# A change to a kernel

A Trainium2 kernel in raw Bass. Each change is traced through the code before it is run; then its result is given, and at the end why.

## The inputs

From the reference program:

~~~python
kernel_name = 'mk_decoder_preln_d1_seqx_r8_90e990'
~~~

The reference program's inputs, by name, type and shape:

~~~text
x: float32 [1, 1024, 128]
ctx_1024: float32 [1, 6404, 128]
L0_attn_down_w: float32 [128, 64]
L0_attn_down_b: float32 [64]
L0_attn_up_w: float32 [64, 128]
L0_attn_up_b: float32 [128]
L0_attn_norm1_w: float32 [64]
L0_attn_norm2_w: float32 [128]
L0_attn_qkv1_w: float32 [32, 96]
L0_attn_qkv1_b: float32 [96]
L0_attn_proj1_w: float32 [32, 32]
L0_attn_proj1_b: float32 [32]
L0_attn_rpb1: float32 [19, 8]
L0_attn_qkv2_w: float32 [32, 96]
L0_attn_qkv2_b: float32 [96]
L0_attn_proj2_w: float32 [32, 32]
L0_attn_proj2_b: float32 [32]
L0_attn_rpb2: float32 [39, 8]
L0_attn_ffn_w1: float32 [128, 256]
L0_attn_ffn_b1: float32 [256]
L0_attn_ffn_w2: float32 [256, 128]
L0_attn_ffn_b2: float32 [128]
L0_xattn_Wq: float32 [128, 128]
L0_ffn_router_w: float32 [128, 8]
L0_ffn_router_b: float32 [8]
L0_ffn_sw1: float32 [128, 256]
L0_ffn_sb1: float32 [256]
L0_ffn_sw2: float32 [256, 128]
L0_ffn_sb2: float32 [128]
L0_ffn_rw1: float32 [8, 128, 256]
L0_ffn_rb1: float32 [8, 256]
L0_ffn_rw2: float32 [8, 256, 128]
L0_ffn_rb2: float32 [8, 128]
~~~

## The kernel

This version passes the check below. Parts that the changes do not touch are left out, as marked.

~~~python
from contextlib import ExitStack
import concourse.bass as bass
from concourse import mybir
F32 = mybir.dt.float32
F32R = mybir.dt.float32r
BF16 = mybir.dt.bfloat16
ALU = mybir.AluOpType
ACT = mybir.ActivationFunctionType
AX = mybir.AxisListType
P = 128
T = 1024
D = 128
NT = T // P
HALVES = 2
TH = NT // HALVES
CH = T // HALVES
DI = 64
C = DI // 2
HD = 4
HID = 256
NC = HID // P
# ... lines 22 to 24 left out
QKV = 3 * C
DEEP = 3
# ... lines 27 to 33 left out
BRANCHES = (dict(w=10, groups=2, windows=(52, 51)), dict(w=20, groups=4, windows=(27, 25)))
for _b in BRANCHES:
    _b["shift"] = _b["w"] // 2
    _b["slots"] = P // _b["groups"]
    _b["nh"] = 8 // _b["groups"]
    _b["cols"] = 3 * HD * _b["nh"]
    _b["chunks"] = -(-_b["w"] // 4)
    _b["first"] = (_b["shift"], _b["shift"] - _b["windows"][0] * _b["w"])
FRONT = -(-max(_b["windows"][0] * _b["w"] - _b["shift"] for _b in BRANCHES) // P)
PARTS = (slice(0, FRONT), slice(FRONT, NT))
BIAS_AT = (BRANCHES[1]["w"] * BRANCHES[1]["nh"] * BRANCHES[1]["w"], 0)
BIAS_SEL = BIAS_AT[0] + BRANCHES[0]["w"] * BRANCHES[0]["nh"] * BRANCHES[0]["w"]
BIAS_COLS = BIAS_SEL + 2 * P
BIAS_LOW, BIAS_MASK, BIAS_ROWS = 32, 64, 65
XCOLS = 640
MARGIN = BRANCHES[1]["shift"]
V_N2, V_B1, V_UPB, V_PB, V_N1, V_EB1 = 0, 1, 3, 4, 5, 7
NV = V_EB1 + EX * NC
R_DB, R_B2, R_RB = 0, DI, DI + D
NR = R_RB + E
K_ROWS = 0
K_COLS = K_ROWS + NR
NK = K_COLS + NV
L_FOLD = 0
L_CAUSAL = L_FOLD + 96
L_ROUTER = L_CAUSAL + P
L_TRI = L_ROUTER + E
L_FFN1 = L_TRI + E * E
L_FFN2 = L_FFN1 + HID
NL = L_FFN2 + HID
def spread(ap, axis, n):
    ap = ap.unsqueeze(axis)
    shape = list(ap.shape)
    shape[axis] = n
    return ap.broadcast_to(shape)
def decoder_layer(nc, x, x_cols, ctx, first, consts, proj_up, up_w, qkv_w, bias, late, moe_w1, moe_w2,
                  moe_b2, out):
    with ExitStack() as stack:
        def sb(name, shape, dt=F32):
            return stack.enter_context(nc.sbuf_tensor(name, shape, dt))
        def sem(name):
            return stack.enter_context(nc.semaphore(name))
        gate_rows = nc.dram_tensor("gate_rows", (EX, T), F32).ap()
        ps = stack.enter_context(nc.psum_tensor("ps", [P, 8, 512], F32))
        x_sb = sb("x_sb", [P, NT, D])
        first_sb = sb("first_sb", [P, DI + P + P])
        down_sb, ident = first_sb[:, 0:DI + P], first_sb[:, DI + P:DI + 2 * P]
        consts_sb = sb("consts_sb", [P, NK])
        rows_sb = consts_sb[:, K_ROWS:K_COLS]
        cols_sb = consts_sb[:, K_COLS:NK]
        late_sb = sb("late_sb", [P, NL])
        fold_sb = late_sb[:, L_FOLD:L_CAUSAL]
        causal_sb = late_sb[:, L_CAUSAL:L_ROUTER]
        router_sb = late_sb[:, L_ROUTER:L_TRI]
        tri_sb = late_sb[:, L_TRI:L_FFN1]
        ffn_w1_sb = late_sb[:, L_FFN1:L_FFN2]
        ffn_w2_sb = late_sb[:, L_FFN2:NL].rearrange("p (c n) -> p c n", c=NC)
        proj_up_sb = sb("proj_up_sb", [C, 2, 2, D])
# ... lines 92 to 98 stand in the diff
        zeros16 = sb("zeros16", [P, 512], BF16)
        ident16 = sb("ident16", [P, P], BF16)
        causal16 = sb("causal16", [P, P], BF16)
        minus_half = sb("minus_half", [P, NT])
        downc = sb("downc", [P, DI])
        pu = [sb(f"pu{b['w']}", [P, 4, D]) for b in BRANCHES]
        out_bias = sb("out_bias", [P, 1])
        st = sb("st", [P, NT, 6])
        mv = sb("mv", [P, NT, 2])
        rstd0 = sb("rstd0", [P, NT])
        xn = sb("xn", [P, NT, D])
        xs = sb("xs", [P, NT, D])
        ss = sb("ss", [P, NT])
        rstd1 = sb("rstd1", [P, NT])
        half_ident = sb("half_ident", [P, P])
        stat = [sb(f"stat{b['w']}", [P, 2, b["w"] * b["nh"]]) for b in BRANCHES]
        vn = [sb(f"vn{b['w']}", [P, b["w"] * b["nh"] * HD]) for b in BRANCHES]
        ox = [sb(f"ox{b['w']}", [P, 4 * b["chunks"], C]) for b in BRANCHES]
        ot = [sb(f"ot{b['w']}", [P, b["chunks"] * b["slots"]]) for b in BRANCHES]
        xcT = sb("xcT", [P, 1100])
        xp = [sb(f"xp_{h}", [P, TH, D]) for h in range(2)]
        ss2 = [sb(f"ss2_{h}", [P, TH]) for h in range(2)]
        rstd2 = [sb(f"rstd2_{h}", [P, TH]) for h in range(2)]
        ffn_hids = sb("ffn_hids", [P, 2, NC, CH])
        ffn_hid = [ffn_hids[:, h] for h in range(2)]
        gates_late = ffn_hids[:].rearrange("p a c n -> p (a c) n")
        bias_sb = ffn_hids[0:BIAS_ROWS].rearrange("p a c n -> p (a c n)")[:, 0:BIAS_COLS]
        hid = sb("hid", [P, DEEP, NC, CH])
        x1 = [sb(f"x1_{h}", [P, TH, D]) for h in range(2)]
        st2 = [sb(f"st2_{h}", [P, TH, 6]) for h in range(2)]
        mv2 = [sb(f"mv2_{h}", [P, TH, 2]) for h in range(2)]
        rstd3 = [sb(f"rstd3_{h}", [P, TH]) for h in range(2)]
        xl = [sb(f"xl_{h}", [P, TH, D]) for h in range(2)]
        x1T = [sb(f"x1T_{h}", [P, CH]) for h in range(2)]
        kT = sb("kT", [P, T])
        gT = sb("gT", [P, T])
        v_sb = sb("v_sb", [P, NT, D])
        pr = sb("pr", [P, 2, T])
        prT = sb("prT", [P, 2, T])
        nmx = sb("nmx", [P, NT])
        den = sb("den", [P, NT])
        rden = sb("rden", [P, NT])
        xfT = [sb(f"xfT_{h}", [P, CH]) for h in range(2)]
        mv3 = sb("mv3", [P, NT, 2])
        rstd4 = sb("rstd4", [P, NT])
        lg = [sb(f"lg_{h}", [P, TH, E]) for h in range(2)]
        lmx = [sb(f"lmx_{h}", [P, TH]) for h in range(2)]
        lsum = [sb(f"lsum_{h}", [P, TH]) for h in range(2)]
        gt = [sb(f"gt_{h}", [P, TH, E * E]) for h in range(2)]
        eq = [sb(f"eq_{h}", [P, TH, E * E]) for h in range(2)]
        wts = [sb(f"wts_{h}", [P, TH, ROWS]) for h in range(2)]
        wts_hi = [sb(f"wts_hi_{h}", [P, TH, EX], F32R) for h in range(2)]
        wT = sb("wT", [EX, CH])
        w_parts = sb("w_parts", [ROWS, CH], F32R)
        acc = sb("acc", [P, NT, D])
        x2 = [acc[:, h * TH:(h + 1) * TH, :] for h in range(2)]
        xT_sb = acc[:].rearrange("p t d -> p (t d)")
# ... lines 156 to 163 stand in the diff
            def under(name, shape, dt=F32):
                return early.enter_context(nc.sbuf_tensor(name, shape, dt))
            moe_w1_sb = under("moe_w1_sb", [P, EX, HID])
            prod = [under(f"prod{b['w']}", [P, HD + 1, n]) for b, n in zip(BRANCHES, elems)]
            qkv = [[under(f"qkv{b['w']}_{h}", [P, 3 * HD, b["w"], b["nh"]]) for h in range(2)] for b in BRANCHES]
            moe_w2_sb = under("moe_w2_sb", [P, EX, NC, D])
            bias_parts = under("bias_parts", [BIAS_ROWS, BIAS_COLS], F32R)
            xi = under("xi", [P, NT, DI])
            xi2 = under("xi2", [P, NT, DI])
            hT, sq = [None] * HALVES, [None] * HALVES
            for h in range(HALVES):
                hT[h] = under(f"hT_{h}", [P, CH])
                sq[h] = under(f"sq_{h}", [P, TH, D])
        sc = [prod[b][:, HD, :] for b in range(2)]
        w2_lo = sb("w2_lo", [P, EX, NC, D], F32R)
        gates = sb("gates", [P, E, CH])
        high = sb("high", [P, DEEP * NC, CH], F32R)
        low = sb("low", [P, DEEP * NC, CH], F32R)
        w2_hi = sb("w2_hi", [P, EX, NC, D], F32R)
        sb("between", [P, 160])
        xf_hi, xf_lo = [None] * HALVES, [None] * HALVES
        for h in range(HALVES):
            xf_hi[h] = sb(f"xf_hi_{h}", [P, CH], F32R)
            xf_lo[h] = sb(f"xf_lo_{h}", [P, CH], F32R)
        ld_down = sem("ld_down")
        ld_x = [sem("ld_x_0"), sem("ld_x_1")]
        ld_xT = [sem("ld_xT_0"), sem("ld_xT_1")]
        ld_vec = sem("ld_vec")
        ld_proj = sem("ld_proj")
        ld_ctx = sem("ld_ctx")
        ld_qkvw = sem("ld_qkvw")
        ld_bias = sem("ld_bias")
        ld_late = sem("ld_late")
        ld_w1 = sem("ld_w1")
        ld_moe = sem("ld_moe")
        ld_b2 = sem("ld_b2")
        gates_stored = sem("gates_stored")
        ld_gate = [[sem(f"ld_gate_{h}_{e}") for e in range(E)] for h in range(HALVES)]
        stored = sem("stored")
        dve_step = sem("dve_step")
        pool_step = sem("pool_step")
# ... lines 205 to 210 stand in the diff
        w2_high_ready = sem("w2_high_ready")
        w2_low_ready = sem("w2_low_ready")
        xf_high_ready = sem("xf_high_ready")
        xf_low_ready = sem("xf_low_ready")
        bias_high = sem("bias_high")
        bias_ready = sem("bias_ready")
        wqc_ps = sem("wqc_ps")
        wqc_ready = sem("wqc_ready")
        setup_ps = sem("setup_ps")
        downc_ready = sem("downc_ready")
        pu_ready = sem("pu_ready")
        out_bias_ready = sem("out_bias_ready")
        stats0 = sem("stats0")
        rstd0_ready = sem("rstd0_ready")
        xi_ps = sem("xi_ps")
        xi_taken = sem("xi_taken")
        ss_ready = sem("ss_ready")
        rstd1_ready = sem("rstd1_ready")
        xin_ready = sem("xin_ready")
        xn_ready = sem("xn_ready")
        win_ps = [sem("win10_ps"), sem("win20_ps")]
        win_ready = [[sem(f"win{b['w']}_ready_{h}") for h in range(HALVES)] for b in BRANCHES]
        qkv_ps = [sem("qkv10_ps"), sem("qkv20_ps")]
        qkv_act = [sem("qkv10_act"), sem("qkv20_act")]
        half_ready = sem("half_ready")
        qk_ready = [sem("qk10_ready"), sem("qk20_ready")]
        qk_ps = [sem("qk10_ps"), sem("qk20_ps")]
        wv_ready = [sem("wv10_ready"), sem("wv20_ready")]
        va_ready = [sem("va10_ready"), sem("va20_ready")]
        wv_ps = [sem("wv10_ps"), sem("wv20_ps")]
        sc_ready = [sem("sc10_ready"), sem("sc20_ready")]
        exp_ready = [sem("exp10_ready"), sem("exp20_ready")]
        vn_ready = [sem("vn10_ready"), sem("vn20_ready")]
        ox_ready = [sem("ox10_ready"), sem("ox20_ready")]
        ot_ps = [sem("ot10_ps"), sem("ot20_ps")]
        ot_ready = [sem("ot10_ready"), sem("ot20_ready")]
        xc_ps = [sem("xc10_ps"), sem("xc20_ps")]
        xc20_ready = sem("xc20_ready")
        xc_ready = sem("xc_ready")
        xc_tok_ps = sem("xc_tok_ps")
        xp_ready = sem("xp_ready")
        xs_begun = sem("xs_begun")
        xs_ready = sem("xs_ready")
        ss2_ready = sem("ss2_ready")
        rstd2_ready = sem("rstd2_ready")
        h_ready = sem("h_ready")
        hT_ps = sem("hT_ps")
        hT_ready = sem("hT_ready")
        ffn_h_ps = sem("ffn_h_ps")
        ffn_h_ready = sem("ffn_h_ready")
        ffn_ps = sem("ffn_ps")
        x1_ready = sem("x1_ready")
        stats2 = sem("stats2")
        rstd3_ready = sem("rstd3_ready")
        x1T_ps = sem("x1T_ps")
        x1T_ready = sem("x1T_ready")
        k_ps = sem("k_ps")
        k_ready = sem("k_ready")
# ... lines 269 to 311 left out
        def window_out(b, h):
            return ps[:, 4 * h + 1 - b, 0:(HD + 1) * BRANCHES[b]["w"] * BRANCHES[b]["nh"]]
        def qk_parts(b, h):
            return 2 if (b, h) in PAIRED else HD
        def qk_count(b, h):
            return sum(1 if (b, u) in PAIRED else HD for u in range(h))
# ... lines 318 to 323 left out
        def hidden_at(q):
            n = q % (DEEP * NC)
            return hid[:, n // NC, n % NC, :]
# ... lines 327 to 367 left out
        def score_at(t, a):
            if t < TH:
                return (t % 2) * 512
            if t % 2 == 0:
                return (4 + a) * 512
            return 6 * 512 if a == 0 else 6 * 512 - P * (t - 3)
        def score_cols(t):
            n = P * (t + 1)
            at = min(score_at(t, a) for a in range(t // 4 + 1))
            return ps[:].rearrange("p b n -> p (b n)")[:, at:at + n]
        def key_at(t, k):
            if t < TH or t % 2 == 0:
                return k * P
            return (k - 4) * P if k >= 4 else (k + t - 3) * P
        def parts_before(t):
            return sum(len(pT_parts(u)) for u in range(t))
        @block.sync
        def _(sp):
            for n, part in enumerate(PARTS):
                cols = slice(part.start * P, part.stop * P)
                sp.dma_start(x_sb[:, part, :], x[:, part, :]).then_inc(ld_x[n], 16)
                sp.dma_start(xT_sb[:, cols], x_cols[:, cols]).then_inc(ld_xT[n], 16)
            sp.dma_start(consts_sb[:], consts).then_inc(ld_vec, 16)
            sp.dma_start(ctx_sb, ctx).then_inc(ld_ctx, 16)
            sp.dma_start(bias_sb, bias).then_inc(ld_bias, 16)
            sp.dma_start(moe_w1_sb[:], moe_w1).then_inc(ld_w1, 16)
            sp.dma_start(late_sb[:], late).then_inc(ld_late, 16)
            sp.dma_start(moe_w2_sb[:], moe_w2).then_inc(ld_moe, 16)
            sp.dma_start(moe_b2_sb[:], moe_b2).then_inc(ld_b2, 16)
            for h in range(HALVES):
                sp.wait_ge(wT_ready, h + 1)
                sp.dma_start(gate_rows[:, h * CH:(h + 1) * CH], wT[:]).then_inc(gates_stored, 16)
                sp.wait_ge(gates_stored, 16 * (h + 1))
                if h == 0:
                    sp.wait_ge(wv_ps[0], HALVES)
                    sp.wait_ge(wv_ps[1], HALVES)
                else:
                    sp.wait_ge(ffn_ps, NT)
                for e in range(1, EX):
                    if h and e > E // 2:
                        sp.wait_ge(gated, gated_count(0, e - E // 2))
                    sp.dma_start(gate(h, e), gate_rows[e:e + 1, h * CH:(h + 1) * CH].broadcast_to([P, CH])).then_inc(ld_gate[h][e - 1], 16)
            out_v = out.rearrange("o (t p) d -> (o p) t d", p=P)
            for h in range(HALVES):
                for t in range(TH):
                    sp.wait_ge(x3_ready, h * TH + t + 1)
                    sp.dma_start(out_v[:, h * TH + t, :], acc[:, h * TH + t, :]).then_inc(stored, 16)
            sp.wait_ge(stored, 16 * NT)
        @block.gpsimd
        def _(pool):
            steps = [0]
            def step(ins):
                steps[0] += 1
                ins.then_inc(pool_step, 1)
            def settle():
                pool.wait_ge(pool_step, steps[0])
            pool.memset(zeros16[:], 0.0).then_inc(zeros_clear, 1)
            step(pool.memset(minus_half[:], -0.5))
# ... lines 426 to 431 stand in the diff
                pool.tensor_tensor(dst, dst, minus_half[:, 0:dst.shape[1]], ALU.pow).then_inc(ready, count)
            def rstd0_pow(n):
                pool.wait_ge(stats0, PARTS[n].stop)
                rstd(rstd0[:, PARTS[n]], mv[:, PARTS[n], 1], 1.0, 1e-5, rstd0_ready)
            def xn_tiles():
                pool.wait_ge(rstd0_ready, 2)
                for t in range(NT):
                    pool.tensor_scalar(xn[:, t, :], x_sb[:, t, :], mv[:, t, 0:1], rstd0[:, t:t + 1],
                                       ALU.subtract, ALU.mult).then_inc(xn_ready, 1)
            def rstd1_pow(n):
                pool.wait_ge(ss_ready, n + 1)
                rstd(rstd1[:, PARTS[n]], ss[:, PARTS[n]], 1.0 / DI, 1e-6, rstd1_ready)
            def clear():
                pool.memset(ox[1][:], 0.0).then_inc(cleared, 1)
                pool.memset(ox[0][:], 0.0).then_inc(cleared, 1)
                for h in range(HALVES):
                    pool.memset(wts[h][:], 1.0).then_inc(cleared, 1)
            def narrow():
                pool.wait_ge(ld_down, 16)
                pool.tensor_copy(ident16[:], ident).then_inc(casts, 1)
                pool.wait_ge(ld_late, 16)
                pool.tensor_copy(causal16[:], causal_sb).then_inc(casts, 1)
            def rstd2_pow(h, k):
                a, z = PIECES[h][k]
                pool.wait_ge(ss2_ready, h * TH + z)
                rstd(rstd2[h][:, a:z], ss2[h][:, a:z], 1.0 / D, 1e-6, rstd2_ready, z - a)
            def xs_add(h, k):
                a, z = PIECES[h][k]
                hs = slice(h * TH + a, h * TH + z)
                pool.wait_ge(xp_ready, h * TH + z)
                pool.wait_ge(xs_begun, 1)
                pool.tensor_tensor(xs[:, hs, :], xs[:, hs, :], xp[h][:, a:z, :], ALU.add).then_inc(xs_ready, z - a)
            def rstd3_pow(h, k):
                a, z = PIECES[h][k]
                pool.wait_ge(stats2, h * TH + z)
                rstd(rstd3[h][:, a:z], mv2[h][:, a:z, 1], 1.0, 1e-5, rstd3_ready, z - a)
# ... lines 468 to 473 stand in the diff
            rstd1_pow(1)
            xn_tiles()
            clear()
            rstd2_pow(0, 0)
            rstd2_pow(0, 1)
            xs_add(0, 0)
            narrow()
            xs_add(0, 1)
            rstd3_pow(0, 0)
            rstd3_pow(0, 1)
            rstd4_pow(0)
            rstd4_pow(1)
            rstd4_pow(2)
            rstd4_pow(3)
            xs_add(1, 0)
            rstd2_pow(1, 0)
            rstd3_pow(1, 0)
            rstd4_pow(4)
            rstd4_pow(5)
            rstd4_pow(6)
            rstd4_pow(7)
        def window_part(b, h):
            a, z = BRANCHES[b]["first"]
            cut = BRANCHES[b]["windows"][0] * BRANCHES[b]["w"] - a
            src = ps[0:C, 2 + 2 * b:4 + 2 * b, :].rearrange("p a n -> p (a n)")
            if h == 0:
                return winT[b][0:C, a:a + cut], src[:, 0:cut]
            return winT[b][0:C, XCOLS + z + cut:XCOLS + z + T], src[:, cut:T]
        @block.scalar
        def _(act):
            act.dma_start(first_sb[:], first).then_inc(ld_down, 16)
            act.dma_start(qkvw_sb[:], qkv_w).then_inc(ld_qkvw, 16)
            act.dma_start(proj_up_sb[:], proj_up).then_inc(ld_proj, 16)
            act.dma_start(upb_sb[:], up_w).then_inc(ld_proj, 16)
            def downc_copy():
                act.wait_ge(setup_ps, 1)
                act.activation(downc[:], ps[:, 7, 0:DI], ACT.Copy).then_inc(downc_ready, 1)
            def wqc_copy():
                act.wait_ge(wqc_ps, 1)
                act.activation(wqc, ps[:, 7, DI:DI + P], ACT.Copy).then_inc(wqc_ready, 1)
            def half_copy():
                act.wait_ge(ld_down, 16)
                act.activation(half_ident[:], ident, ACT.Copy, scale=0.5).then_inc(half_ready, 1)
            def bias_split():
                act.wait_ge(ld_bias, 16)
                act.activation(bias_parts[:], bias_sb, ACT.Copy).then_inc(bias_high, 1)
            def window_cols(b, h):
                act.wait_ge(win_ps[b], h + 1)
                act.wait_ge(win_clear, 4)
                act.wait_ge(ld_vec, 16)
                dst, src = window_part(b, h)
                act.activation(dst, src, ACT.Copy, scale=cols_sb[0:C, V_N1 + b:V_N1 + b + 1]).then_inc(win_ready[b][h], 1)
            def qkv_copy(b, h):
                br = BRANCHES[b]
                act.wait_ge(qkv_ps[b], h + 1)
                src = ps[:, qkv_bank(b, h), 0:br["w"] * br["cols"]]
                src = src.rearrange("p (i c h) -> p c i h", i=br["w"], c=3 * HD)
# ... lines 531 to 541 left out
            def pu_copy():
                act.wait_ge(setup_ps, 2)
                act.wait_ge(cleared, 2)
# ... lines 545 to 557 left out
            def ox_copy(b, h):
                br = BRANCHES[b]
                w, n = br["w"], br["nh"] * HD
                act.wait_ge(vn_ready[b], h + 1)
                act.wait_ge(cleared, 4)
                if h:
                    act.wait_ge(ot_ps[b], h)
                for g in range(br["groups"]):
# ... lines 566 to 614 left out
            def pT_copy(t):
                for n, (engine, a, z) in enumerate(pT_parts(t)):
                    if engine == "act":
# ... lines 618 to 620 left out
                        else:
                            act.wait_ge(qkv_ps[1], HALVES)
                        act.activation(prT[:, t % 2, a * P:z * P], ps[:, pT_bank(t, n), 0:(z - a) * P],
# ... lines 624 to 653 left out
            def w2_high():
                act.wait_ge(ld_moe, 16)
                act.wait_ge(qk_ps[0], HALVES)
                act.wait_ge(qk_ps[1], HALVES)
                act.activation(w2_hi[:], moe_w2_sb[:], ACT.Copy).then_inc(w2_high_ready, 1)
            def moe_gelu(h, e, c):
# ... lines 660 to 663 left out
                else:
                    act.wait_ge(qkv_ps[0], HALVES)
# ... lines 666 to 668 left out
            def moe_high(h, e, c):
# ... lines 670 to 676 left out
                else:
                    act.wait_ge(wv_ps[0], HALVES)
                    act.wait_ge(wv_ps[1], HALVES)
# ... lines 680 to 789 left out
            w_split(1)
            moe_high(0, 6, 1)
            moe_high(0, 7, 0)
            moe_high(0, 7, 1)
            moe_high(0, 8, 0)
            moe_high(0, 8, 1)
            moe_high(1, 0, 0)
            moe_gelu(1, 0, 1)
            moe_high(1, 0, 1)
            moe_gelu(1, 1, 0)
            moe_gelu(1, 1, 1)
            moe_gelu(1, 2, 0)
            moe_high(1, 1, 0)
            moe_high(1, 1, 1)
            moe_high(1, 2, 0)
            moe_gelu(1, 2, 1)
            moe_gelu(1, 3, 0)
            moe_gelu(1, 3, 1)
            moe_gelu(1, 4, 0)
            moe_high(1, 2, 1)
            moe_gelu(1, 4, 1)
            moe_high(1, 3, 0)
            moe_high(1, 3, 1)
            y_copy(0, 0, 4)
            moe_high(1, 4, 0)
            moe_gelu(1, 5, 0)
            moe_gelu(1, 5, 1)
            moe_gelu(1, 6, 0)
            moe_gelu(1, 6, 1)
            moe_high(1, 4, 1)
            moe_high(1, 5, 0)
            moe_high(1, 5, 1)
            moe_high(1, 6, 0)
            moe_high(1, 6, 1)
            moe_gelu(1, 7, 0)
            moe_gelu(1, 7, 1)
            moe_gelu(1, 8, 0)
            moe_high(1, 7, 0)
            moe_gelu(1, 8, 1)
            moe_high(1, 7, 1)
            moe_high(1, 8, 0)
            moe_high(1, 8, 1)
            y_copy(1, 0, 1)
            y_copy(1, 1, 2)
            y_copy(1, 2, 3)
            y_copy(1, 3, 4)
        @block.vector
        def _(dve):
            steps = [0]
            def step(ins):
                steps[0] += 1
                ins.then_inc(dve_step, 1)
            def settle():
                dve.wait_ge(dve_step, steps[0])
            def win_margins(b):
                a, z = BRANCHES[b]["first"]
                cut = BRANCHES[b]["windows"][0] * BRANCHES[b]["w"] - a
# ... lines 847 to 853 stand in the diff
                for t in range(part.start, part.stop):
                    step(dve.bn_stats(st[:, t, :], x_sb[:, t, :]))
                settle()
                for t in range(part.start, part.stop):
                    dve.bn_aggr(mv[:, t, :], st[:, t, :]).then_inc(stats0, 1)
            def xi_squares(n):
                part = PARTS[n]
                tiles = part.stop - part.start
                dve.wait_ge(rstd0_ready, n + 1)
                dve.wait_ge(xi_ps, n + 1)
                dve.wait_ge(ld_vec, 16)
                dve.tensor_tensor(xi[:, part, :], ps[:, 1 - n, 0:tiles * DI].rearrange("p (t n) -> p t n", t=tiles),
                                  spread(rstd0[:, part], 2, DI), ALU.mult).then_inc(xi_taken, 1)
                dve.wait_ge(xi_taken, n + 1)
                step(dve.tensor_tensor(xi[:, part, :], xi[:, part, :], spread(rows_sb[:, R_DB:R_DB + DI], 1, tiles),
                                       ALU.add))
                settle()
                step(dve.tensor_tensor(xi2[:, part, :], xi[:, part, :], xi[:, part, :], ALU.mult))
                settle()
                dve.tensor_reduce(ss[:, part], xi2[:, part, :], AX.X, ALU.add).then_inc(ss_ready, 1)
            def xi_norm(n):
                part = PARTS[n]
                dve.wait_ge(ss_ready, n + 1)
                dve.wait_ge(rstd1_ready, n + 1)
                dve.tensor_tensor(xi2[:, part, :], xi[:, part, :], spread(rstd1[:, part], 2, DI),
                                  ALU.mult).then_inc(xin_ready, 1)
            def window_cols20():
                dve.wait_ge(win_clear, 4)
                dve.wait_ge(win_ps[1], 1)
                dst, src = window_part(1, 0)
                dve.tensor_scalar(dst, src, cols_sb[0:C, V_N1 + 1:V_N1 + 2], None, ALU.mult).then_inc(win_ready[1][0], 1)
            def bias_low():
                dve.wait_ge(bias_high, 1)
                low = slice(BIAS_LOW, BIAS_MASK)
                dve.tensor_tensor(bias_parts[low, 0:BIAS_SEL], bias_sb[low, 0:BIAS_SEL],
                                  bias_parts[low, 0:BIAS_SEL].bitcast(F32), ALU.subtract).then_inc(bias_ready, 1)
            def xs_begin():
                dve.wait_ge(ld_vec, 16)
                for n in range(2):
                    dve.wait_ge(ld_x[n], 16)
                dve.tensor_tensor(xs[:], x_sb[:], spread(rows_sb[:, R_B2:R_B2 + D], 1, NT),
                                  ALU.add).then_inc(xs_begun, 1)
            def w1_low(a):
                dve.wait_ge(w1_high_ready, 1)
                n = EX // W1_CUTS
                e = slice(a * n, (a + 1) * n)
                dve.tensor_tensor(w1_lo[:, e], moe_w1_sb[:, e], w1_hi[:, e].bitcast(F32),
                                  ALU.subtract).then_inc(w1_low_ready, 1)
            SHAPE = "p (j i h) -> p j i h"
            def window_product(b, h, d):
                br = BRANCHES[b]
                w, nh = br["w"], br["nh"]
                dve.wait_ge(qkv_act[b], h + 1)
                if h:
                    dve.wait_ge(wv_ps[b], h)
                q = qkv[b][h][:, d]
                k = qkv[b][h][:, HD + d]
                product = dve.tensor_tensor(prod[b][:, d, :].rearrange(SHAPE, i=w, h=nh),
                                            spread(q, 1, w), spread(k, 2, w), ALU.mult)
                if qk_parts(b, h) == HD:
# ... lines 914 to 930 left out
            def window_weighted(b, h, d):
# ... lines 932 to 935 left out
                v = qkv[b][h][:, 2 * HD + d]
                dve.tensor_tensor(prod[b][:, d, :].rearrange(SHAPE, i=w, h=nh), sc[b].rearrange(SHAPE, i=w, h=nh),
                                  spread(v, 2, w), ALU.mult).then_inc(wv_ready[b], 1)
            def value_add(b, h):
                dve.wait_ge(wv_ready[b], HD * (h + 1))
# ... lines 941 to 948 left out
            def window_values(b, h):
# ... lines 950 to 952 left out
                values = window_out(b, h).rearrange("p (d r) -> p d r", d=HD + 1)
                step(dve.reciprocal(stat[b][:, 1, :], values[:, HD, :]))
                settle()
                if h:
                    dve.wait_ge(ox_ready[b], br["groups"] * h)
                dve.tensor_tensor(vn[b][:].rearrange("p (r d) -> p d r", d=HD), values[:, 0:HD],
                                  spread(stat[b][:, 1, :], 1, HD), ALU.mult).then_inc(vn_ready[b], 1)
# ... lines 960 to 1006 left out
            def pT_copy(t):
                for n, (engine, a, z) in enumerate(pT_parts(t)):
                    if engine == "dve":
# ... lines 1010 to 1012 left out
                        else:
                            dve.wait_ge(qkv_ps[1], HALVES)
                        dve.tensor_copy(prT[:, t % 2, a * P:z * P],
# ... lines 1016 to 1050 left out
            def router(h):
# ... lines 1052 to 1068 left out
                dve.wait_ge(cleared, 4)
# ... lines 1070 to 1299 left out
            x3_tiles(1, 1, 2)
            x3_tiles(1, 2, 3)
            x3_tiles(1, 3, 4)
        @block.tensor
        def _(pe):
            def mm(dst, lhs, rhs, start=True, stop=True):
                return pe.matmul(dst, lhs, rhs, start=start, stop=stop)
            def idle_columns(n, at, after=None, count=1):
                pe.wait_ge(zeros_clear, 1)
                if after is not None:
                    pe.wait_ge(after, count)
                for _ in range(n):
                    mm(ps[:, at, :], zeros16[:, 0:P], zeros16[:])
            def idle_first(n):
                idle_columns(n, 6)
            def idle_narrow(n):
                idle_columns(n, 0, xi_taken, 2)
            def idle_wide(n):
                idle_columns(n, 3, win_ready[0][1])
            def idle_keyed(n):
                idle_columns(n, 6, k_ready)
            def idle_second(n):
                idle_columns(n, 4, win_ready[1][1])
            def idle_scored(n):
                idle_columns(n, 4, qkv_act[1], HALVES)
            def idle_joined(n):
                idle_columns(n, 7, xc20_ready, 2 * HALVES)
            def centre():
                pe.wait_ge(ld_down, 16)
                mm(ps[:, 7, 0:DI], down_sb[:, DI:DI + P], down_sb[:, 0:DI]).then_inc(setup_ps, 1)
            def query_centre():
                pe.wait_ge(ld_down, 16)
                pe.wait_ge(ld_ctx, 16)
                pe.wait_ge(downc_ready, 1)
                mm(ps[:, 7, DI:DI + P], wqT_sb, down_sb[:, DI:DI + P]).then_inc(wqc_ps, 1)
            def xi_rows(n):
                pe.wait_ge(ld_xT[n], 16)
                pe.wait_ge(downc_ready, 1)
                for t in range(PARTS[n].start, PARTS[n].stop):
                    at = (t - PARTS[n].start) * DI
                    last = mm(ps[:, 1 - n, at:at + DI], xT_sb[:, t * P:(t + 1) * P], downc[:])
                last.then_inc(xi_ps, 1)
            def keys(a):
                pe.wait_ge(ld_ctx, 16)
                pe.wait_ge(downc_ready, 1)
                pe.wait_ge(wqc_ready, 1)
                mm(ps[:, 6 + a, :], wqT_sb, ctxT_sb[:, a * 512:(a + 1) * 512]).then_inc(k_ps, 1)
            def channels(b, n):
                pe.wait_ge(xin_ready, n + 1)
                if n:
                    pe.wait_ge(win_ready[b][0], 1)
                for t in range(PARTS[n].start, PARTS[n].stop):
                    last = pe.transpose(ps[0:C, 2 + 2 * b + t // 4, (t % 4) * P:(t % 4 + 1) * P],
                                        xi2[:, t, b * C:(b + 1) * C], ident)
                last.then_inc(win_ps[b], 1)
            def qkv_rows(b, h, start=0, stop=None):
                br = BRANCHES[b]
                stop = br["w"] if stop is None else stop
# ... lines 1358 to 1363 stand in the diff
                        pe.wait_ge(win_ready[1][1], 1)
                cols = winT[b][:, h * XCOLS:h * XCOLS + br["slots"] * br["w"]]
                cols = cols.rearrange("p (s i) -> p i s", i=br["w"])
                n, s = br["cols"], br["slots"]
                for i in range(start, stop):
                    for g in range(br["groups"]):
                        last = mm(ps[g * s:(g + 1) * s, qkv_bank(b, h), i * n:(i + 1) * n], cols[:, i, :],
                                  qkvw_sb[:, b, g * n:(g + 1) * n])
                if stop == br["w"]:
                    last.then_inc(qkv_ps[b], 1)
            def scores_side(a):
                pe.wait_ge(k_ready, 1)
                mm(ps[:, 6 + a, :], wqc, kT[:, a * 512:(a + 1) * 512]).then_inc(g_ps, 1)
            def proj_up():
                pe.wait_ge(ld_proj, 32)
                pe.wait_ge(ld_vec, 16)
                pe.wait_ge(qkv_act[1], 1)
                for b in range(2):
                    mm(ps[:, 0, 128 * b:128 + 128 * b], projT_sb[:, b, :], up_sb[:, b, :])
                mm(ps[:, 0, 256:257], upb_sb[:], cols_sb[0:DI, V_PB:V_PB + 1]).then_inc(setup_ps, 1)
            def qk_sum(b, h, n):
                banks = window_sum(b, h)
                if n == 0:
                    pe.wait_ge(qkv_act[b], h + 1)
                    if b == 1 and h == 0:
                        pe.wait_ge(win_ready[0][1], 1)
                    if b == 1 and h == 1:
                        pe.wait_ge(v_ready, 1)
                pe.wait_ge(half_ready, 1)
                pe.wait_ge(qk_ready[b], qk_count(b, h) + (1 if (b, h) in PAIRED else n + 1))
                src = prod[b][:, n, :]
                for a in range(b + 1):
                    last = mm(banks[:, a, :], half_ident[:], src[:, 400 * a:400 * a + 400],
                              start=(n == 0), stop=(n == qk_parts(b, h) - 1))
                if n == qk_parts(b, h) - 1:
                    last.then_inc(qk_ps[b], 1)
                if n == 0:
                    pe.wait_ge(bias_ready, 1)
                    k = BIAS_ROWS if h == 0 else BIAS_MASK
                    for a in range(b + 1):
                        at = BIAS_AT[b] + 400 * a
                        mm(banks[:, a, :], bias_parts[0:k, BIAS_SEL + b * P:BIAS_SEL + (b + 1) * P],
                           bias_parts[0:k, at:at + 400], start=False, stop=False)
            def value_sum(b, h, part=0, parts=1):
                w = BRANCHES[b]["w"]
                if b == 1 and h == 0:
                    pe.wait_ge(pu_ready, 8)
                    pe.wait_ge(out_bias_ready, 1)
                if halved(b, h):
                    pe.wait_ge(va_ready[b], sum(halved(b, u) for u in range(h + 1)))
                    w //= 4 if (b, h) in QUARTERED else 2
                else:
                    pe.wait_ge(wv_ready[b], HD * (h + 1))
                src = prod[b][:].rearrange("p d (j r) -> p d j r", j=BRANCHES[b]["w"])
                dst = window_out(b, h).rearrange("p (d r) -> p d r", d=HD + 1)
                for j in range(part * w // parts, (part + 1) * w // parts):
                    last = mm(dst, ident, src[:, :, j, :], start=(j == 0), stop=(j == w - 1))
                if part == parts - 1:
# ... lines 1422 to 1427 left out
            def out_columns(b, h):
                br = BRANCHES[b]
                pe.wait_ge(ox_ready[b], br["groups"] * (h + 1))
# ... lines 1431 to 1459 left out
            def h_columns(h, k):
                a, z = PIECES[h][k]
                pe.wait_ge(h_ready, h * TH + z)
                if k:
                    pe.wait_ge(sc_ready[1], HALVES)
# ... lines 1465 to 1473 left out
            def ffn_output(h, k):
# ... lines 1475 to 1477 left out
                if k:
                    pe.wait_ge(sc_ready[1], HALVES)
# ... lines 1480 to 1533 left out
            def values(t):
# ... lines 1535 to 1539 left out
                for k in range(t + 1):
                    last = mm(value_cols(t), prT[:, t % 2, k * P:(k + 1) * P], v_sb[:, k, :],
# ... lines 1542 to 1600 left out
            def y_tokens(h, a, z):
# ... lines 1602 to 1606 left out
                else:
                    pe.wait_ge(y_ready, TH)
                    pe.wait_ge(x3_ready, TH)
                    pe.wait_ge(wT_ready, HALVES)
                    pe.wait_ge(moe_h_ready, HALVES * EX * NC - 2)
# ... lines 1612 to 1789 left out
            hidden(0, 8, 1)
            weight_rows(1)
            hidden(1, 0, 0)
            hidden(1, 0, 1)
            hidden(1, 1, 0)
            hidden(1, 1, 1)
            hidden(1, 2, 0)
            output(0, 6, 1)
            output(0, 7, 0)
            output(0, 7, 1)
            output(0, 8, 0)
            output(0, 8, 1)
            output(1, 0, 0)
            output(1, 0, 1)
            hidden(1, 2, 1)
            hidden(1, 3, 0)
            hidden(1, 3, 1)
            hidden(1, 4, 0)
            output(1, 1, 0)
            hidden(1, 4, 1)
            output(1, 1, 1)
            hidden(1, 5, 0)
            output(1, 2, 0)
            hidden(1, 5, 1)
            hidden(1, 6, 0)
            hidden(1, 6, 1)
            output(1, 2, 1)
            expert_bias(1)
            y_tokens(0, 0, 4)
            hidden(1, 7, 0)
            output(1, 3, 0)
            output(1, 3, 1)
            output(1, 4, 0)
            hidden(1, 7, 1)
            hidden(1, 8, 0)
            hidden(1, 8, 1)
            output(1, 4, 1)
            output(1, 5, 0)
            output(1, 5, 1)
            output(1, 6, 0)
            output(1, 6, 1)
            output(1, 7, 0)
            output(1, 7, 1)
            output(1, 8, 0)
            output(1, 8, 1)
            y_tokens(1, 0, 1)
            y_tokens(1, 1, 2)
            y_tokens(1, 2, 3)
            y_tokens(1, 3, 4)
def kernel(**inputs):
    import numpy as np
    import concourse.bacc as bacc
    from concourse.bass_utils import run_bass_kernel_spmd
    a = {n: np.asarray(v) for n, v in inputs.items()}
    f = np.float32
    def attn(name):
        return a["L0_attn_" + name]
    def moe(name):
# ... lines 1848 to 1854 stand in the diff
        at, sel = BIAS_AT[b], BIAS_SEL + b * P
        i = np.arange(w)
        r = attn(f"rpb{n}")[i[:, None] - i[None, :] + w - 1]
        r = r.reshape(w, w, g, nh).transpose(2, 1, 0, 3).reshape(g, -1)
        apart = (i[:, None] < br["shift"]) != (i[None, :] < br["shift"])
        bias[BIAS_MASK, at:at + r.shape[1]] = np.where(np.repeat(apart[:, :, None], nh, 2), f(-100), f(0)).reshape(-1)
        for k in (0, BIAS_LOW):
            bias[k:k + g, at:at + r.shape[1]] = r
            bias[k:k + g, sel:sel + P] = np.arange(P) // br["slots"] == np.arange(g)[:, None]
        bias[BIAS_MASK, sel:sel + P] = np.arange(P) % br["slots"] == 0
    cols = np.zeros((P, NV), f)
    cols[:, V_N2] = attn("norm2_w")
    cols[:, V_B1:V_B1 + NC] = attn("ffn_b1").reshape(NC, P).T
    cols[:, V_UPB] = attn("up_b")
    cols[:DI, V_PB] = np.concatenate([attn("proj1_b"), attn("proj2_b")])
    cols[:C, V_N1:V_N1 + 2] = attn("norm1_w").reshape(2, C).T
    b1 = np.concatenate([moe("sb1")[None], moe("rb1")], 0)
    cols[:, V_EB1:] = b1.reshape(EX * NC, P).T
    rows = np.concatenate([attn("down_b"), attn("ffn_b2"), moe("router_b")])
    slot = np.arange(P)
    fold = np.concatenate([slot[:, None] % br["slots"] == np.arange(br["slots"]) for br in BRANCHES], 1).astype(f)
    tri = np.tile(np.tril(np.ones((E, E), f), -1).reshape(1, -1), (P, 1))
    causal = np.triu(np.full((P, P), MASKED, f), 1)
    w2 = np.concatenate([moe("sw2")[None], moe("rw2")], 0)
    b2 = np.tile(np.concatenate([moe("sb2")[None], moe("rb2")], 0), (3, 1))
    arrays = {
        "x": a["x"][0].reshape(NT, P, D).transpose(1, 0, 2),
        "x_cols": a["x"][0].T,
        "ctx": np.concatenate([a["ctx_1024"][0, :T].T, a["L0_xattn_Wq"].T], 1),
        "first": np.concatenate([attn("down_w"), (np.eye(P) - 1.0 / P).astype(f), np.eye(P, dtype=f)], 1),
        "consts": np.concatenate([np.tile(rows, (P, 1)), cols], 1),
        "proj_up": np.stack([np.stack([np.tile(attn(f"proj{n}_w").T, (1, 4)) for n in (1, 2)], 1),
                             attn("up_w").reshape(2, C, D).transpose(1, 0, 2)], 1),
        "up_w": attn("up_w"),
        "qkv_w": np.stack([grouped(n, br["groups"]) for n, br in zip((1, 2), BRANCHES)], 1),
        "bias": bias,
        "late": np.concatenate([fold, causal, moe("router_w"), tri, attn("ffn_w1"),
                                attn("ffn_w2").reshape(NC, P, D).transpose(1, 0, 2).reshape(P, -1)], 1),
        "moe_w1": np.concatenate([moe("sw1")[None], moe("rw1")], 0).transpose(1, 0, 2),
        "moe_w2": w2.reshape(EX, NC, P, D).transpose(2, 0, 1, 3),
        "moe_b2": b2,
    }
    arrays = {n: np.ascontiguousarray(v) for n, v in arrays.items()}
    nc = bacc.Bacc("TRN2", target_bir_lowering=False, num_devices=1)
    args = {n: nc.dram_tensor("in_" + n, v.shape, F32, kind="ExternalInput").ap() for n, v in arrays.items()}
    out = nc.dram_tensor("out", (1, T, D), F32, kind="ExternalOutput").ap()
    decoder_layer(nc, out=out, **args)
    r = run_bass_kernel_spmd(nc, [{"in_" + n: v for n, v in arrays.items()}], core_ids=[0])
    return r.results[0]["out"]
~~~

## The check

Each version is built for the chip and then run in the instruction-level simulator with its race detector on. The run must end, and the outputs must be finite and agree with the reference within bounds. A version can fail by a data race, a semaphore race, a deadlock, NaN or inf, wrong values, a read of memory that it has not written, or a refusal by the build. The simulator fills memory that was never written with NaN and refuses most reads of bytes that still belong to an earlier tile. The race detector takes semaphore waits and drains, with what follows from them, as order. Queue order serves between TensorE's matmuls and transposes, except in the row-tile case below; on another engine it does not order a compute instruction's write after an earlier compute instruction's read, whatever the distance. It also counts as data races, when nothing orders them, two engines on one PSUM bank and 32-partition quadrant, reads included; two matmuls from different row tiles of one tiling mode into one bank and quadrant; and two Pool instructions in which different Q7 cores both read or both write the same 16 partitions, the cores being counted from each operand's start partition. A wait on an engine's compute instruction covers its earlier compute instructions. Most reads of SBUF or PSUM bytes last written under another tensor's name are refused, padding included.

## Change 1, to the kernel above

~~~diff
--- before.py
+++ after.py
@@ -92,7 +92,7 @@
         projT_sb = proj_up_sb[:, 0]
         up_sb = proj_up_sb[:, 1]
         upb_sb = sb("upb_sb", [DI, D])
-        qkvw_sb = sb("qkvw_sb", [C + 1, 2, QKV])
+        qkvw_sb = sb("qkvw_sb", [P, 2, QKV])
         moe_b2_sb = sb("moe_b2_sb", [ROWS, D])
         b2_parts = sb("b2_parts", [ROWS, D], F32R)
         elems = [b["w"] * b["nh"] * b["w"] for b in BRANCHES]
@@ -156,8 +156,8 @@
         pr_cols = pr[:].rearrange("p a n -> p (a n)")
         ctx_sb = pr_cols[:, 0:T + D]
         ctxT_sb, wqT_sb, wqc = ctx_sb[:, 0:T], ctx_sb[:, T:T + D], pr_cols[:, T + D:T + 2 * D]
-        winT = [hid[0:C + 1].rearrange("p a c n -> p (a c n)")[:, 0:HALVES * XCOLS],
-                prT[0:C + 1].rearrange("p a n -> p (a n)")[:, 0:HALVES * XCOLS]]
+        winT = [hid[:].rearrange("p a c n -> p (a c n)")[:, 0:HALVES * XCOLS],
+                prT[:].rearrange("p a n -> p (a n)")[:, 0:HALVES * XCOLS]]
         w1_hi = sb("w1_hi", [P, EX, HID], F32R)
         w1_lo = sb("w1_lo", [P, EX, HID], F32R)
         with ExitStack() as early:
@@ -205,6 +205,7 @@
         zeros_clear = sem("zeros_clear")
         cleared = sem("cleared")
         win_clear = sem("win_clear")
+        win_rows = sem("win_rows")
         casts = sem("casts")
         w1_high_ready = sem("w1_high_ready")
         w1_low_ready = sem("w1_low_ready")
@@ -426,6 +427,12 @@
             pool.memset(pu[0][:], 0.0).then_inc(cleared, 1)
             pool.memset(pu[1][:], 0.0).then_inc(cleared, 1)
             settle()
+            def window_rows():
+                pool.wait_ge(zeros_clear, 1)
+                pool.wait_ge(cleared, 2)
+                for b in range(2):
+                    pool.memset(winT[b][2 * C:P, :], 1.0).then_inc(win_rows, 1)
+                pool.wait_ge(win_rows, 2)
             def rstd(dst, src, scale, eps, ready, count=1):
                 step(pool.tensor_scalar(dst, src, scale, eps, ALU.mult, ALU.add))
                 settle()
@@ -468,6 +475,7 @@
             def rstd4_pow(t):
                 pool.wait_ge(stats3, t + 1)
                 rstd(rstd4[:, t:t + 1], mv3[:, t, 1:2], 1.0, 1e-5, rstd4_ready)
+            window_rows()
             rstd0_pow(0)
             rstd0_pow(1)
             rstd1_pow(0)
@@ -847,7 +855,7 @@
                 dve.memset(winT[b][0:C, 0:a], 0.0)
                 dve.memset(winT[b][0:C, a + cut:XCOLS + z + cut], 0.0)
                 dve.memset(winT[b][0:C, XCOLS + z + T:2 * XCOLS], 0.0).then_inc(win_clear, 1)
-                dve.memset(winT[b][C:C + 1, :], 1.0).then_inc(win_clear, 1)
+                dve.memset(winT[b][C:2 * C, :], 1.0).then_inc(win_clear, 1)
             def x_moments(n):
                 part = PARTS[n]
                 dve.wait_ge(ld_x[n], 16)
@@ -1358,6 +1366,7 @@
                 if start == 0:
                     pe.wait_ge(ld_qkvw, 16)
                     pe.wait_ge(win_clear, 4)
+                    pe.wait_ge(win_rows, 2)
                     pe.wait_ge(xi_taken, 2)
                     pe.wait_ge(win_ready[b][h], 1)
                     if h == 1:
@@ -1848,7 +1857,8 @@
         return a["L0_ffn_" + name]
     def grouped(n, groups):
         w = np.concatenate([attn(f"qkv{n}_w"), attn(f"qkv{n}_b")[None]], 0)
-        return w.reshape(C + 1, 3, groups, -1, HD).transpose(0, 2, 1, 4, 3).reshape(C + 1, QKV)
+        w = w.reshape(C + 1, 3, groups, -1, HD).transpose(0, 2, 1, 4, 3).reshape(C + 1, QKV)
+        return np.concatenate([w, np.zeros((P - C - 1, QKV), f)], 0)
     bias = np.zeros((BIAS_ROWS, BIAS_COLS), f)
     for b, (n, br) in enumerate(zip((1, 2), BRANCHES)):
         w, g, nh = br["w"], br["groups"], br["nh"]
~~~

### Trace

1. The hunks in order.
   - `qkvw_sb` grows from `[C + 1, 2, QKV]` to `[P, 2, QKV]`, so 33 partitions become 128.
   - `winT[0]` (over `hid`) and `winT[1]` (over `prT`) now view all 128 partitions, 1280 columns each.
   - A new semaphore `win_rows` appears.
   - A Pool function `window_rows()` holds two waits, two memsets of `winT[b][64:128]`, and a wait.
   - It is called before `rstd0_pow(0)`.
   - The DVE ones memset covers rows 32:64 instead of 32:33.
   - `qkv_rows` on the PE gains `pe.wait_ge(win_rows, 2)`.
   - On the host, `grouped` appends `P - C - 1` = 95 zero rows.

2. Shapes. The left-out constants do not hide C = 32, and QKV = 96. `grouped` makes (33, 96) and concatenates (95, 96), giving (128, 96). `np.stack(..., 1)` over two branches gives (128, 2, 96), which equals `qkvw_sb`, so the DMA shapes match. Inside `grouped` the name `w` is local. Per partition the tensor is still 2·96·4 = 768 bytes, so there is no growth along the free dimension.

3. Values. Rows 0:32 of `winT` hold the channels, row 32 holds ones against the bias row of the weights, and rows 33:128 hold ones against zeros. The added products are 1.0 · 0.0 = 0 exactly. Would any row hold NaN, which zero weights would not cancel? Rows 32:64 come from DVE and 64:128 from Pool, both over `:` of a 1280-column view. The matmul reads `h * XCOLS : h * XCOLS + slots * w`. Branch 0 has 64·10 = 640 columns and branch 1 has 32·20 = 640, so h = 1 ends at 1280. Every column read in rows 32:128 is written. Rows 0:32 are written by the margin memsets and `window_part`, unchanged.

4. Names. `winT` is a view of `hid` and `prT`, not a new tensor, so the bytes are read under the name they were written with. In the printed allocations both stand in their own `sb` calls, outside the `early` stack. No earlier tenant of another name shows there.

5. Operand legality. DVE memset on partitions 32:64 starts at 32 with 32 partitions, and Pool memset on 64:128 starts at 64 with 64. Both are fp32 SBUF outputs, and neither touches PSUM. The matmul now contracts K = 128. Its lhsT is `cols[:, i, :]` with 64 or 32 columns, the output is `ps[g*s:(g+1)*s]`, and M is 64 at starts 0/64 or 32 at 0/32/64/96. The Trainium skill states that the column tile comes from the output's start partition at 0/32/64/96 and the row from the operands' start. The operands start at row 0, so tile (0, 32j) is the described small-M case.

6. PSUM. Could the wider row span create a row-tile conflict in a bank? All groups g in one bank start at row 0 and use all 128 rows, so there is only one row tile and no pair from different ones among them. Different groups write different quadrants. Each matmul has start and stop true with nothing accumulating, so the bit clearing over a zero region harms no partial sum. Bank choice and readers are untouched.

7. Pool against Pool. Core counting starts at each operand's start partition. For `pool.memset(winT[b][2 * C:P, :], 1.0)` core 0 writes partitions 64:80, while in a 128-partition memset core 4 writes them. Is any earlier full-width Pool write unordered with it? Earlier ones are `zeros16` (increments `zeros_clear`), `minus_half` (a `step`), and `pu[0]` and `pu[1]` (`cleared`). The lines `settle()`, `pool.wait_ge(zeros_clear, 1)` and `pool.wait_ge(cleared, 2)` cover all four. The two window memsets share a start partition, hence the same cores. The next Pool instruction is the tensor_scalar in `rstd0_pow(0)`, across 128 partitions. `pool.wait_ge(win_rows, 2)` stands before it, so the different core split is ordered there as well.

8. Semaphores. `cleared` reaches 2 from the two `pu` memsets. The later increments in `clear()` come after the Pool's own wait, so the wait can only be met by those two. `zeros_clear` has one increment among the printed lines. `win_rows` gets 1 + 1 = 2 and is only waited at 2, with no clear. `win_clear` keeps two increments per branch, 4 for both, so `wait_ge(win_clear, 4)` is still exact. The printed semaphores come to roughly 120 and one is added; the left-out lines, about 40 of them, cannot be counted.

9. Deadlock. `window_rows()` waits only on Pool's own earlier memsets. The PE waits on `win_rows` from Pool, which at that point depends on no PE work. No cycle forms.

10. Write to matmul read. `qkv_rows` waits `win_clear` 4 and `win_rows` 2 in `if start == 0`. Split calls with start > 0 come later on the same queue after that wait, assuming each branch-half begins at 0, as the unchanged `win_clear` wait already requires. `ld_qkvw` 16 is the full DMA count, so all 128 weight rows have landed.

11. Later overwriting of the same bytes. `hid` slots 0 to 2 are rewritten by `moe_gelu` over all 128 partitions. Does that now race with Pool's write of rows 64:128 or with the PE's wider reads? The printed `act.wait_ge(qkv_ps[0], HALVES)` waits for the matmuls of both halves, which followed `win_rows` ≥ 2, so both hazards close through one chain. For `prT`, both ACT and DVE copies print `wait_ge(qkv_ps[1], HALVES)`, which closes the same way. The conditions around those else branches are left out. Rows 0:33 already needed the identical order for the same columns, and the writers cover whole partitions.

12. DVE and Pool side by side. DVE writes partitions 0:64 in `win_margins`, and ACT and DVE window copies write 0:32. Pool writes 64:128. The partition ranges are disjoint, so no pair overlaps even though nothing orders Pool against DVE here.

13. Weighing. The riskiest new access is the Pool memset starting at partition 64, whose core split differs from its neighbours. It is closed in front by `settle()` and the two waits, and behind by `pool.wait_ge(win_rows, 2)`. The second risk, stale or unwritten rows read by the K = 128 matmul, is closed by `pe.wait_ge(win_rows, 2)` together with `win_clear`. The results should stay the same, since only exact zeros are added. The forecast is a pass, with a small remainder for left-out lines.

Verdict before the run: it passes the check (chance of passing: 89 in 100).

### Result

The version passed the check. It also gave the right result on a Trainium2 chip.

## Why change 1 passed

A near version failed with a data race:

~~~text
RaceCondition: Serialization hazard (Pool instruction with Q7 core 4 writing SBUF partitions 64-79 then Pool instruction with Q7 core 0 writing SBUF partitions 64-79): the earlier instruction is Pool instruction #8 and engine Pool is only synchronized with Pool instructions through #6 when the current instruction issues; two Q7 cores both reading, or both writing, the same 16 SBUF partitions at the same time can corrupt data and hang the Pool engine (seen on trn2 hardware). Make the Pool engine wait for the earlier instruction's completion before it issues the current one.
Earlier instruction:
[cut]
~~~

From that version to this one:

~~~diff
--- before.py
+++ after.py
@@ -429,6 +429,9 @@
             settle()
             def window_rows():
+                pool.wait_ge(zeros_clear, 1)
+                pool.wait_ge(cleared, 2)
                 for b in range(2):
                     pool.memset(winT[b][2 * C:P, :], 1.0).then_inc(win_rows, 1)
+                pool.wait_ge(win_rows, 2)
             def rstd(dst, src, scale, eps, ready, count=1):
                 step(pool.tensor_scalar(dst, src, scale, eps, ALU.mult, ALU.add))
~~~

The rule comes from the message and from the check, which counts the cores from each operand's start partition: two Pool instructions in which different Q7 cores write the same 16 partitions need a completion wait between them. The change could most easily have broken at `pool.memset(winT[b][2 * C:P, :], 1.0)`. With C = 32 it starts at partition 64, so core 0 writes 64-79. The full-width memsets of `zeros16`, `minus_half`, `pu[0]` and `pu[1]` give 64-79 to core 4. The buffers differ, but the hazard goes by partitions.

`settle()` waits on `pool_step`, which only `minus_half` has raised by then, so it reaches no further than that memset. `pool.wait_ge(cleared, 2)` covers both `pu` memsets, which are the last Pool work before the call.

The near version lacked this wait. Its message has core 4, then core 0, on 64-79, with earlier instruction #8 and Pool synchronized only through #6. That fits #6 as `minus_half`, and #8 is likely `pool.memset(pu[1][:], 0.0)`; the message cuts off before naming it.

The added `pool.wait_ge(win_rows, 2)` guards the other side, before the full-width tensor_scalar of `rstd0_pow(0)`. A version without only that wait was not run.

The trace in hindsight. The forecast was right. Step 7 decided it: it counted core 0 against core 4 on 64:80 and closed both sides with the right waits. Recounted, `settle()` reaches `minus_half`, and `cleared` at 2 reaches both `pu` memsets; `zeros_clear` adds nothing beyond these, which agrees with the step's joint claim. 

Step 11 rested on branch conditions in left-out lines. Step 8's total was an estimate because some semaphores are not printed. Step 10 assumed that each branch-half begins at 0. For the checker, the pass settles these doubts, along with the K = 128 operands of step 5 and the zero products of step 3. The chip gave the right result too.

To carry over. When a Pool instruction whose operand starts at a partition other than 0 is put among full-width Pool instructions, count the Q7 cores from each start partition and check that a completion wait covers the last Pool instruction before it and another precedes the next one. A wait on an earlier step, like `settle()` here, does not cover memsets issued after that step.
